# A change to a kernel

A Trainium2 kernel in raw Bass. Each change is traced through the code before it is run; then its result is given, and at the end why.

## The inputs

From the reference program:

~~~python
kernel_name = 'mk_decoder_preln_d2_seqx_r8_d50dd4'
~~~

The reference program's inputs, by name, type and shape:

~~~text
x: float32 [1, 1024, 128]
ctx_768: float32 [1, 6404, 96]
L0_attn_Wq: float32 [16, 128, 64]
L0_attn_Wk: float32 [16, 128, 64]
L0_attn_Wv: float32 [16, 128, 64]
L0_attn_Wp: float32 [1024, 128]
L0_attn_bp: float32 [128]
L0_xattn_Wq: float32 [128, 1024]
L0_xattn_Wk: float32 [96, 1024]
L0_xattn_Wv: float32 [96, 1024]
L0_xattn_Wo: float32 [1024, 128]
L0_xattn_bo: float32 [128]
L0_ffn_gate_w: float32 [128, 8]
L0_ffn_gate_b: float32 [8]
L0_ffn_sh_w1: float32 [128, 512]
L0_ffn_sh_b1: float32 [512]
L0_ffn_sh_w2: float32 [512, 128]
L0_ffn_sh_b2: float32 [128]
L0_ffn_ew1: float32 [8, 128, 512]
L0_ffn_eb1: float32 [8, 512]
L0_ffn_ew2: float32 [8, 512, 128]
L0_ffn_eb2: float32 [8, 128]
L1_attn_Wq: float32 [128, 128]
L1_attn_Wkv: float32 [128, 128]
L1_attn_Wout: float32 [128, 128]
L1_attn_bout: float32 [128]
L1_xattn_Wq: float32 [128, 512]
L1_xattn_Wk: float32 [96, 512]
L1_xattn_Wv: float32 [96, 512]
L1_xattn_Wo: float32 [512, 128]
L1_xattn_bo: float32 [128]
L1_ffn_Wg: float32 [128, 8]
L1_ffn_gamma: float32 [8, 128]
L1_ffn_beta: float32 [8, 128]
L1_ffn_W1: float32 [8, 128, 512]
L1_ffn_b1: float32 [8, 512]
L1_ffn_W2: float32 [8, 512, 128]
L1_ffn_b2: float32 [8, 128]
~~~

## The kernel

This version passes the check below. Parts that the changes do not touch are left out, as marked.

~~~python
from contextlib import ExitStack
import numpy as np
import concourse.bass as bass
from concourse import mybir
F32 = mybir.dt.float32
F32R = mybir.dt.float32r
ALU = mybir.AluOpType
ACT = mybir.ActivationFunctionType
AX = mybir.AxisListType
P = 128
N = 1024
D = 128
NT = N // P
# ... lines 14 to 16 left out
class Schedule:
    def __init__(self, keys, packed):
# ... lines 19 to 22 left out
        self.wide = wide = keys > N
        self.bufs = 6 if wide else 8
        self.groups = -(-self.tiles // 2)
        final = self.groups - 1
        self.alt = self.chunks - 4 if wide else 0
# ... lines 28 to 32 left out
        if wide:
            self.side[1][0, 0] = ("Q", 1)
            for c in self.order:
                first = min(g for (g, _), unit in zip(self.places[1], self.maxima[1]) if unit[2] == c)
                if first:
                    self.side[1][first - 1, 0] = ("K", c)
                else:
                    self.side[0][final - 1, 0] = ("K", c)
            for half, jobs in enumerate(([("V", c) for c in range(self.chunks)] + [("Q", 0)], [])):
                g = 2
                for job in [("D", 1 - half), ("YA", 1 - half), ("YB", 1 - half)] + jobs:
# ... lines 44 to 47 left out
        elif packed:
            for half in range(2):
                self.side[half] = {(2, 0): ("D", 1 - half), (2, 1): ("YA", 1 - half), (3, 0): ("YB", 1 - half),
                                   (3, 1): ("M", 1 - half)}
        else:
            self.side[0] = {(0, 0): ("Q", 0), (0, 1): ("K", 0), (1, 0): ("K", 1), (1, 1): ("D", 1), (2, 0): ("YA", 1),
                            (2, 1): ("YB", 1), (3, 0): ("Q", 1), (3, 1): ("M", 1)}
            self.side[1] = {(0, 0): ("V", 0), (1, 0): ("V", 1), (1, 1): ("D", 0), (2, 0): ("YA", 0), (2, 1): ("YB", 0),
# ... lines 56 to 82 left out
    def of_next(self, job):
        return job[0] in ("Q", "K", "V") or job == ("M", 0)
    def job(self, p, job, end=False):
        return len(self.lead) + p * len(self.jobs) + (self.jobs_at_end if end else self.jobs).index(job)
# ... lines 87 to 98 left out
class Pair:
    def __init__(self, p, par, hp):
        self.p, self.par, self.hp = p, par, hp
        self.first = isinstance(p, int) and p == 0
    def next(self):
        return Pair(self.p + 1, 1 - self.par, self.hp + self.par)
    def back(self):
        return Pair(self.p - 1, 1 - self.par, self.hp - (1 - self.par))
def pair_at(p):
    return Pair(p, p % 2, p // 2)
def over_pairs(eng, pairs, period):
    period(pair_at(0), False)
# ... lines 111 to 113 left out
    period(pair_at(pairs - 1), True)
def attention(nc, held, name, pairs, keys, X, ident, w, bias, xt, src=None, C=P, src_in=None, packed=None,
              scale=0.125):
    plan = Schedule(keys, packed is not None)
    TILES, CHUNKS, STEPS, ALT = plan.tiles, plan.chunks, plan.steps, plan.alt
    BUFS, GROUPS = plan.bufs, plan.groups
    ALT_KEYS = TILES * P - ALT * CHUNK
    ALT_END = keys - ALT * CHUNK
    with ExitStack() as ctx:
        def sb(n, shape, dt=F32):
            return ctx.enter_context(nc.sbuf_tensor(f"{name}_{n}", shape, dt))
        def sem(n):
            return held.enter_context(nc.semaphore(f"{name}_{n}"))
        if packed is None:
            if ALT:
                KHM, KLM = sb("KHM", [P, ALT * CHUNK], F32R), sb("KLM", [P, ALT * CHUNK], F32R)
            KHA = [sb(f"KHA{i}", [P, ALT_KEYS], F32R) for i in range(2)]
# ... lines 131 to 137 stand in the diff
            QS = [sb(f"QS{i}", [P, N], F32R) for i in range(2)]
        V = [sb(f"V{i}", [P, TILES, P]) for i in range(2)]
        PR = [sb(f"PR{i}", [P, 2, HALF]) for i in range(BUFS)]
        SH = [sb(f"SH{i}", [P, HALF], F32R) for i in range(2)]
        ONE = sb("ONE", [P, P], F32R)
        NM = sb("NM", [P, 4, 2, 64])
        MX = sb("MX", [P, 4, 2, plan.columns])
        OT = sb("OT", [P, HALF])
        RDEN = sb("RDEN", [P, 8])
        WO = sb("WO", [P, D])
        ones = sb("ones", [P, 2])
        BIAS = sb("BIAS", [P, D])
        def psum(n, banks):
            return ctx.enter_context(nc.psum_tensor(f"{name}_{n}", [P, 512 * banks], F32))
        S = [psum(f"S{i}", 2) for i in range(2)]
        XB = psum("XB", 2)
# ... lines 154 to 160 stand in the diff
        s_done, p_done, pv_done, evac = sem("s_done"), sem("p_done"), sem("pv_done"), sem("evac")
        summed, v_copied, v_made, v_taken = [sem(n) for n in ("summed", "v_copied", "v_made", "v_taken")]
        ROWS = [slice(0, 64), slice(64, 128)]
        LAST = pair_at(pairs - 1)
        FILLS = 5 + (4 if packed is None and TILES * P > keys else 0 if packed is None else 12)
        def high_parts(pair, job, end):
            if pair is None:
                return QK_LEAD.index(job) + 1
            return len(QK_LEAD) + pair.p * len(QK_JOBS) + (QK_END if end else QK_JOBS).index(job) + 1
        def number(pair, job, end):
            return plan.lead.index(job) if pair is None else plan.job(pair.p, job, end)
        def of_pair(pair, job):
            if pair is None:
                return pair_at(0)
            if plan.of_next(job):
# ... lines 176 to 182 stand in the diff
        def maxima_at(half, group, place, end):
            if end and half == 1:
                return []
            return [i for i, at in enumerate(plan.places[half]) if at == (group, place)]
        def steps_of(group):
            return range(2 * group, min(2 * group + 2, TILES))
        LEAD = [("side", ("Q", 0)), ("side", ("K", 0)), ("side", ("Q", 1)), ("V", 0)] if packed is None else []
        for c in range(CHUNKS):
            mine = [("max", i) for i, unit in enumerate(plan.maxima[0]) if unit[2] == c]
            LEAD += mine[:2]
# ... lines 193 to 198 stand in the diff
        plan.lead = [job for kind, job in LEAD if kind == "side"]
# ... lines 200 to 205 stand in the diff
            return KHM, KLM, c * CHUNK
        def q_at(par, half):
            return QH[2 * par + half], QL[2 * par + half]
        def lead_bank(i):
            return (XB, *S)[i % 3]
        with nc.Block() as block:
            @block.sync
            def _(sp):
                sp.dma_start(BIAS[:], bias.partition_broadcast(P)).then_inc(bias_in, 16)
                def load_q(p):
# ... lines 216 to 223 stand in the diff
                    for h in range(2):
                        rows = slice(64 * h, 64 * h + 24)
                        sp.dma_start(KS[pair.par][rows, :].bitcast(F32), packed["k"][2 * pair.p + h, :, :])\
                          .then_inc(kq_in[pair.par], 16)
                        sp.dma_start(QS[pair.par][rows, :].bitcast(F32), packed["q"][2 * pair.p + h, :, :])\
                          .then_inc(kq_in[pair.par], 16)
# ... lines 230 to 236 stand in the diff
                load_o(0)
                def period(pair, two_more):
                    if packed is not None:
                        if not pair.first:
                            sp.wait_ge(s_done, plan.step(pair.p, 0, 0))
                        load_packed(pair.next())
                    elif pair.first:
                        sp.wait_ge(side_done, plan.lead.index(("Q", 1)) + 1)
# ... lines 245 to 252 stand in the diff
                    if not pair.first:
                        sp.wait_ge(side_done, plan.job(pair.p, ("YB", 1)) + 1)
                        load_o(pair.p)
                    if packed is None and two_more:
                        if not plan.wide:
# ... lines 258 to 264 stand in the diff
                            sp.wait_ge(side_done, plan.job(pair.p, ("K", plan.order[-1])) + 1)
                            load_k(pair.p + 2)
                period(pair_at(0), True)
                if pairs > 4:
                    with sp.Fori(0, (pairs - 4) // 2) as it:
                        period(Pair(1 + 2 * it, 1, it), True)
                        period(Pair(2 + 2 * it, 0, it + 1), True)
                period(pair_at(pairs - 3), True)
                period(pair_at(pairs - 2), False)
                sp.wait_ge(side_done, plan.job(pairs - 1, ("YB", 1), True) + 1)
                load_o(pairs - 1)
            @block.gpsimd
            def _(pool):
# ... lines 278 to 293 left out
                if packed is not None:
                    for i in range(2):
                        fill(KS[i][:].bitcast(F32), 0.0)
                        fill(QS[i][:].bitcast(F32), 0.0)
                        fill(V[i][:], 0.0)
                        fill(V[i][:, :, 32:33], 1.0)
                        fill(V[i][:, :, 96:97], 1.0)
# ... lines 301 to 303 left out
                def add(pair, half, t):
# ... lines 305 to 310 left out
                    if t == 1:
                        if not pair.first:
                            if half == 0:
                                pool.wait_ge(side_done, plan.job(pair.p - 1, ("D", 0)) + 1)
                            else:
                                pool.wait_ge(side_done, plan.job(pair.p, ("D", 1)) + 1)
# ... lines 317 to 321 left out
                def copy_v(pair):
                    for h in range(2):
                        pool.tensor_copy(V[pair.par][:, :, 64 * h:64 * h + 8],
                                         packed["v"][:, :, bass.ds(16 * pair.p + 8 * h, 8)]).then_inc(v_copied, 1)
                if packed is not None:
                    copy_v(pair_at(0))
                def period(pair, end):
                    if packed is not None:
                        if not end:
                            if not pair.first:
                                pool.wait_ge(pv_done, plan.step(pair.p, 0, 0))
                            copy_v(pair.next())
                        return
                    for half in range(2):
                        for t in range(TILES):
                            add(pair, half, t)
                over_pairs(pool, pairs, period)
# ... lines 339 to 345 stand in the diff
                    act.wait_ge(side_done, n + 1)
                    if job[0] == "Q":
                        qh, _ = q_at(to.par, job[1])
                        act.activation(qh[:], SIDE[:], ACT.Copy, scale=scale).then_inc(side_act, 1)
                    elif job[0] == "K":
                        c, m = job[1], plan.chunk_keys(job[1])
                        kh, _, at = k_at(to.par, c)
                        if pair is not None and c < ALT:
                            act.wait_ge(s_done, plan.step(pair.p, 1, 4 * c + 3) + 1)
                        act.activation(kh[:, at:at + m], SIDE[:, 0:m], ACT.Copy).then_inc(side_act, 1)
                    else:
                        if not pair.first:
                            act.wait_ge(pv_done, plan.step(pair.p, 0, 0))
                        take_v(job[1], to, SIDE).then_inc(side_free, 1)
                def take_v(c, to, bank):
                    m = plan.chunk_keys(c)
                    whole, rest = divmod(m, P)
                    t0 = c * CHUNK // P
                    copy = act.activation(V[to.par][:, t0:t0 + whole, :],
                                          bank[:, 0:whole * P].rearrange("p (t e) -> p t e", e=P), ACT.Copy)
                    if rest:
                        copy = act.activation(V[to.par][0:rest, t0 + whole, :], bank[0:rest, whole * P:(whole + 1) * P],
                                              ACT.Copy)
                    return copy
                def take_output(pair, half, end):
                    act.wait_ge(pv_done, plan.step(pair.p, half, TILES - 1) + 1)
                    if half == 0:
                        act.wait_ge(side_done, plan.job(pair.p, ("YB", 1), end) + 1)
                    else:
                        act.wait_ge(side_done, plan.job(pair.p, ("YB", 0), end) + 1)
                    act.activation(OT[:], O[:], ACT.Copy).then_inc(evac, 1)
                def probabilities(pair, half, t):
                    u = half * TILES + t
                    g = plan.step(pair.p, half, t)
                    kp = plan.tile_keys(t)
                    act.wait_ge(s_done, g + 1)
                    if not (pair.first and u < BUFS):
                        act.wait_ge(pv_done, g - BUFS + 1)
                        if packed is None:
                            owner, was = (pair, u - BUFS) if u >= BUFS else (pair.back(), u - BUFS + STEPS)
                            n = plan.added(owner.p, *divmod(was, TILES))
                            act.wait_ge(summed, n)
                    act.activation(PR[u % BUFS][0:kp, :, :].rearrange("p h q -> p (h q)"), S[u % 2][0:kp, :], ACT.Exp)\
                       .then_inc(p_done, 1)
# ... lines 390 to 398 stand in the diff
                            for t in steps_of(group):
                                probabilities(pair, half, t)
                            for job in side_jobs(half, group, 0, end) + side_jobs(half, group, 1, end):
                                side(pair, job, end)
                            if group == 0:
                                if half:
                                    take_output(pair, 0, end)
                                elif not pair.first:
                                    take_output(pair.back(), 1, False)
                over_pairs(act, pairs, period)
                take_output(LAST, 1, True)
            @block.vector
            def _(dve):
                dve.wait_ge(bias_in, 16)
                dve.tensor_tensor(X[:], X[:], BIAS[:].unsqueeze(1).broadcast_to([P, NT, D]), ALU.add)\
                   .then_inc(bias_added, 1)
                def output(half, ps, h, n):
                    dve.wait_ge(side_free, n)
                    last = None
                    for t in range(4):
                        xt = X[:, 4 * half + t, :]
                        last = dve.scalar_tensor_tensor(xt, ps[:, t * D:(t + 1) * D], RDEN[:, 2 * t + h:2 * t + h + 1],
                                                        xt, ALU.mult, ALU.add)
                    last.then_inc(side_free, 1)
                def side(pair, job, end):
# ... lines 424 to 430 stand in the diff
                        dve.wait_ge(side_free, n)
                        dve.engine_nop().then_inc(side_free, 1)
                        return
                    dve.wait_ge(side_done, n + 1)
                    if kind == "Q":
                        qh, ql = q_at(to.par, job[1])
                        dve.wait_ge(side_act, high_parts(pair, job, end))
                        dve.scalar_tensor_tensor(ql[:], SIDE[:], scale, qh[:].bitcast(F32), ALU.mult, ALU.subtract)\
                           .then_inc(side_free, 1)
                    elif kind == "K":
                        m = plan.chunk_keys(job[1])
                        kh, kl, at = k_at(to.par, job[1])
# ... lines 443 to 445 left out
                    elif kind == "M":
                        dve.tensor_copy(SH[job[1]][:], SIDE[:]).then_inc(side_free, 1)
                    elif kind == "D":
                        dve.reciprocal(RDEN[:], SIDE[:, 0:8]).then_inc(side_free, 1)
                    else:
                        if pair.first:
                            dve.wait_ge(bias_added, 1)
                        output(job[1], SIDE, "YA YB".split().index(kind), n)
                def maximum(n, bank, unit):
                    q, tiles, _, column, _, m = unit
                    dve.wait_ge(x_done, n + 1)
                    dve.tensor_reduce(MX[:, q:q + tiles, :, column], bank[:].rearrange("p (h k) -> p h k", h=2)
# ... lines 458 to 463 left out
                for kind, job in LEAD:
                    if kind == "max":
                        maximum(job, lead_bank(job), plan.maxima[0][job])
                    elif kind == "side":
# ... lines 468 to 493 left out
            def _(pe):
# ... lines 495 to 499 left out
                            last = pe.matmul(SIDE[:, 2 * t:2 * t + 2], OT[:, q], ones[:], start=True, stop=True)
                            continue
                        for h in range(2):
                            last = pe.matmul(SIDE[:, 2 * t + h:2 * t + h + 1], SUM[half][:, h, q], ones[:, 0:1],
                                             start=True, stop=True)
                    return last
                def outputs(h):
                    last = None
                    for t in range(4):
                        last = pe.matmul(SIDE[:, t * D:(t + 1) * D], OT[ROWS[h], t * P:(t + 1) * P], WO[ROWS[h], :],
                                         start=True, stop=True)
                    return last
# ... lines 512 to 522 stand in the diff
                    kind = job[0]
                    n = number(pair, job, end)
                    to = of_pair(pair, job)
                    last = None
                    if pair is not None or n:
                        pe.wait_ge(side_free, n)
                    if absent(pair, job):
                        last = pe.matmul(SIDE[0:1, 0:1], ident[:, 0:1], ident[:, 0:1], start=True, stop=True)
                    elif kind == "Q":
                        pe.wait_ge(wq_in, 16 * (to.p + 1))
                        last = pe.matmul(SIDE[:], WQ[:], xt[:, job[1] * HALF:(job[1] + 1) * HALF], start=True, stop=True)
                    elif kind == "K":
                        c, m = job[1], plan.chunk_keys(job[1])
                        pe.wait_ge(wk_in, 16 * (to.p + 1))
                        last = pe.matmul(SIDE[:, 0:m], WK[0:C, :], src[0:C, c * CHUNK:c * CHUNK + m], start=True, stop=True)
                    elif kind == "V":
                        last = values(job[1], to, SIDE)
                    elif kind == "M":
                        pe.wait_ge(shift_ready, 1 if pair is None else 2 * to.p + job[1] + 1)
# ... lines 542 to 544 left out
                    elif kind == "D":
                        if packed is None:
                            pe.wait_ge(summed, plan.added(to.p, job[1], TILES - 1))
                        else:
                            pe.wait_ge(evac, 2 * to.p + job[1] + 1)
                        last = denominators(job[1])
                    else:
                        pe.wait_ge(evac, 2 * to.p + job[1] + 1)
                        pe.wait_ge(wo_in, 16 * (to.p + 1))
                        last = outputs("YA YB".split().index(kind))
                    last.then_inc(side_done, 1)
                def maximum(pair, half, bank, unit):
                    q, tiles, c, _, first, m = unit
                    last = None
                    for t in range(tiles):
                        for h in range(2):
                            out = bank[:, h * 512 + t * m:h * 512 + (t + 1) * m]
                            if packed is None:
                                qh, _ = q_at(pair.par, half)
                                kh, _, at = k_at(pair.par, c)
                                last = pe.matmul(out, qh[ROWS[h], (q + t) * P:(q + t + 1) * P],
                                                 kh[ROWS[h], at + first:at + first + m], start=True, stop=True)
                            else:
                                at = half * HALF + (q + t) * P
                                k = c * CHUNK + first
# ... lines 570 to 572 left out
                def next_maximum(pair, half, end, i):
                    unit = plan.maxima[half][i]
                    pe.wait_ge(x_free, plan.maximum(pair.p, half, i))
                    if half == 1 and packed is not None:
                        to = pair.next()
                        pe.wait_ge(kq_in[to.par], 64 * (to.hp + 1))
                    elif half == 1:
                        pe.wait_ge(side_free, plan.job(pair.p, ("K", unit[2])) + 1)
                    maximum(pair.next() if half else pair, 1 - half, XB, unit)
                def scores(pair, half, t, end):
                    u = half * TILES + t
                    g = plan.step(pair.p, half, t)
                    if t == 0:
                        if half:
                            pe.wait_ge(side_free, plan.job(pair.p, ("M", 1), end) + 1)
                        elif pair.first:
# ... lines 589 to 591 left out
                    if not (pair.first and u < 2):
# ... lines 593 to 601 left out
                    last = None
                    for i, (stat, mov) in enumerate(terms):
                        for h in range(2):
                            last = pe.matmul(S[u % 2][:, h * 512:(h + 1) * 512], stat[ROWS[h], :], mov[ROWS[h], :],
                                             start=i == 0, stop=i == len(terms) - 1)
                    last.then_inc(s_done, 1)
                def product(pair, half, t):
                    u = half * TILES + t
                    kp = plan.tile_keys(t)
                    if t == 0:
                        if half or not pair.first:
                            pe.wait_ge(evac, 2 * pair.p + half)
# ... lines 614 to 620 stand in the diff
                        last = pe.matmul(O[ROWS[h], :], V[pair.par][0:kp, t, ROWS[h]], PR[u % BUFS][0:kp, h, :],
                                         start=t == 0, stop=t == TILES - 1)
                    last.then_inc(pv_done, 1)
                pe.wait_ge(filled, FILLS)
                if src_in is not None:
                    pe.wait_ge(*src_in)
                if packed is not None:
                    pe.wait_ge(kq_in[0], 64)
# ... lines 629 to 638 stand in the diff
                        unit = plan.maxima[0][job]
                        if packed is None:
                            pe.wait_ge(side_free, plan.lead.index(("K", unit[2])) + 1)
                        maximum(pair_at(0), 0, lead_bank(job), unit)
                def period(pair, end):
                    for half in range(2):
                        for group in range(GROUPS):
                            def maxima(place):
                                for i in maxima_at(half, group, place, end):
                                    next_maximum(pair, half, end, i)
                            def sides(place):
                                for job in side_jobs(half, group, place, end):
                                    side(pair, job, end)
                            due = [(pair, half, t) for t in steps_of(group - 1)] if group else\
                                [(pair, 0, t) for t in steps_of(GROUPS - 1)] if half else\
                                [] if pair.first else [(pair.back(), 1, t) for t in steps_of(GROUPS - 1)]
# ... lines 655 to 658 left out
                            if plan.wide and group == GROUPS - 1:
# ... lines 660 to 676 left out
                pe.wait_ge(wo_in, 16 * pairs)
# ... lines 678 to 686 left out
def layer_norm(nc, sems, name, eps, src, XH, XT, ident, load=None):
    with ExitStack() as ctx:
        def sb(n, shape, dt=F32):
            return ctx.enter_context(nc.sbuf_tensor(f"{name}_{n}", shape, dt))
# ... lines 691 to 698 left out
        with nc.Block() as block:
# ... lines 700 to 705 left out
            def _(dve):
                if load is not None:
                    dve.wait_ge(sems.loaded, 16 * len(load))
                for t in range(NT):
                    dve.bn_stats(STATS[:, t, :], src[:, t, :]).then_inc(sems.stats, 1)
# ... lines 711 to 717 left out
                for t in range(NT):
                    dve.tensor_scalar(XH[:, t, :], src[:, t, :], MV[:, t, 0:1], RSTD[:, t:t + 1],
# ... lines 720 to 737 left out
def small_attention(nc, held, name, ready, X, XT, ident, const, scale):
    QUADS, HEADS, DH = 4, 4, 8
    PERIODS, GROUPS = 2 * QUADS, NT
    SHIFT_ROW, AHEAD = 3 * DH, 4
# ... lines 742 to 744 left out
    with ExitStack() as ctx:
        def sb(n, shape, dt=F32):
            return ctx.enter_context(nc.sbuf_tensor(f"{name}_{n}", shape, dt))
        def sem(n):
            return held.enter_context(nc.semaphore(f"{name}_{n}"))
# ... lines 750 to 753 left out
        Q, K = sb("Q", [P, N]), sb("K", [P, N])
# ... lines 755 to 757 left out
        V = sb("V", [P, NT, 16, 32])
# ... lines 759 to 765 left out
        O, SIDE = psum("O", 1), psum("SIDE", 1)
        filled, projected, turned, split, v_turned, v_copied, pick_in, picked, packed = [
            sem(n) for n in ("filled", "projected", "turned", "split", "v_turned", "v_copied", "pick_in", "picked", "packed")]
        lead_done, lead_free, x_done, x_free, shift_ready = [
            sem(n) for n in ("lead_done", "lead_free", "x_done", "x_free", "shift_ready")]
        side_done, side_free, evac, inverted = [sem(n) for n in ("side_done", "side_free", "evac", "inverted")]
        s_done, p_done, pv_done, bias_added = [sem(n) for n in ("s_done", "p_done", "pv_done", "bias_added")]
        QUARTER = [slice(32 * j, 32 * j + 32) for j in range(HEADS)]
# ... lines 774 to 776 left out
        for p in range(PERIODS):
# ... lines 778 to 783 left out
            elif p % 2 and p + 1 < PERIODS:
# ... lines 785 to 791 left out
        def units_of(p, g):
            first = (p * GROUPS + g + 1) * AHEAD
            return [k for k in range(first, first + AHEAD) if UNITS + k < PERIODS * UNITS]
        with nc.Block() as block:
            @block.gpsimd
            def _(pool):
                pool.memset(V[:], 1.0).then_inc(filled, 1)
                pool.memset(NM[:], 0.0).then_inc(filled, 1)
            @block.tensor
            def _(pe):
                def pick(terms, q, half, out):
                    rows = QUARTER[q]
                    for i, (which, parts) in enumerate(terms):
                        last = pe.matmul(out, PICK[rows, which * P:(which + 1) * P], parts[rows, halves(half)],
# ... lines 806 to 808 left out
                def scores(out, p, t, c, j):
                    q, half = divmod(p, 2)
                    rows = QUARTER[j]
                    at = half * HALF + t * P
                    return pe.matmul(out, QS[q % 2][rows, at:at + P], KS[q % 2][rows, c * CHUNK:(c + 1) * CHUNK],
                                     start=True, stop=True)
                def maximum(k):
# ... lines 816 to 818 left out
                    if (t, c, j) == (0, 0, 0):
                        if p % 2 == 0:
                            pe.wait_ge(side_free, number["Q0", p // 2] + 1)
                        elif p > 1:
                            pe.wait_ge(side_free, number["Q1", p // 2] + 1)
                    scores(XB[:, halves(k % 2)], p, t, c, j).then_inc(x_done, 1)
                def side(job):
# ... lines 826 to 835 left out
                    elif kind[0] == "K":
                        last = pick(KEYS, of, int(kind[1]), SIDE[:])
                    elif kind[0] == "Q":
                        last = pick(QUERIES, of, int(kind[1]), SIDE[:])
                    elif kind == "T":
# ... lines 841 to 843 left out
                    elif kind == "B":
                        for t in range(4):
                            last = pe.transpose(SIDE[:, t * P:(t + 1) * P], OQ[:, t * P:(t + 1) * P], ident[:])
                    else:
                        for t in range(4):
                            last = pe.matmul(SIDE[:, t * D:(t + 1) * D], OT[:, t * P:(t + 1) * P], WO[:, of // 2, :],
                                             start=True, stop=True)
                    last.then_inc(side_done, 1)
                def tiles(p, t):
# ... lines 853 to 856 left out
                    for pair in range(2):
                        if g:
                            pe.wait_ge(p_done, 2 * (g - 1) + pair + 1)
                        for h in range(2):
                            rows = QUARTER[2 * pair + h]
                            last = pe.matmul(S[pair][:, halves(h)], KS[q % 2][rows, t * P:(t + 1) * P],
                                             QS[q % 2][rows, halves(half)], start=True, stop=True)
                        last.then_inc(s_done, 1)
                def products(g):
# ... lines 866 to 869 left out
                    for j in range(HEADS):
                        last = pe.matmul(O[QUARTER[j], :], V[:, t, HEADS * (p // 2) + j, :], PR[g % 3][:, j, :],
# ... lines 872 to 874 left out
                for w, at in ((2, (XB, XB)), (3, (O, SIDE)), (0, (S[0], S[0])), (1, (S[1], S[1]))):
# ... lines 876 to 878 left out
                for half in range(2):
                    pe.wait_ge(turned, 3 * half + 3)
                    for t in range(4):
                        k = half * HALF + t * P
                        last = pe.transpose(XB[:, k:k + P], K[:, k:k + P], ident[:])
                    last.then_inc(v_turned, 1)
                pe.wait_ge(pick_in, 1)
                for half in range(2):
                    pe.wait_ge(split, 1 + half)
                    pe.wait_ge(turned, 7 if half == 0 else 11)
                    pick(KEYS, 0, half, (O, SIDE)[half][:]).then_inc(picked, 1)
# ... lines 890 to 923 left out
            def _(dve):
# ... lines 925 to 943 left out
                turn(K, 0, 0, XB[:, halves(0)], O[:])
                turn(K, 0, 1, XB[:, halves(1)], SIDE[:])
                low(KL, K, KH, 0, 1.0, 1)
                turn(Q, 1, 0, S[0][:, halves(0)], S[1][:, halves(0)])
                low(KL, K, KH, 1, 1.0, 2)
                turn(Q, 1, 1, S[0][:, halves(1)], S[1][:, halves(1)])
                low(QL, Q, QH, 0, scale, 3)
                low(QL, Q, QH, 1, scale, 4)
                dve.tensor_tensor(X[:], X[:], BIAS[:].unsqueeze(1).broadcast_to([P, NT, D]), ALU.add).then_inc(bias_added, 1)
# ... lines 953 to 969 left out
                def side(job):
# ... lines 971 to 977 left out
                    elif kind == "T":
# ... lines 979 to 984 left out
                    elif kind == "Y":
# ... lines 986 to 1010 left out
            def _(act):
# ... lines 1012 to 1015 left out
                def values(half):
                    act.wait_ge(v_turned, half + 1)
                    act.wait_ge(filled, 1)
                    act.activation(V[:, 4 * half:4 * half + 4, :, 0:DH].rearrange("p t h e -> p (t h) e"),
                                   XB[:, halves(half)].rearrange("p (h e) -> p h e", e=DH), ACT.Copy).then_inc(v_copied, 1)
                def keys(q, half, bank):
                    return act.activation(KS[q % 2][:, halves(half)], bank, ACT.Identity, bias=PICK_IN[:, 4 * P:])
                def queries(q, half, bank):
                    return act.activation(QS[q % 2][:, halves(half)], bank, ACT.Copy)
                act.wait_ge(*ready)
                act.activation(PICK[:], PICK_IN[:, 0:4 * P], ACT.Copy).then_inc(pick_in, 1)
                high(KH, K, 0, 1.0, 3)
                high(KH, K, 1, 1.0, 6)
                values(0)
                values(1)
                act.wait_ge(picked, 1)
                keys(0, 0, O[:]).then_inc(packed, 1)
                high(QH, Q, 0, scale, 10)
                act.wait_ge(picked, 2)
                keys(0, 1, SIDE[:]).then_inc(packed, 1)
                high(QH, Q, 1, scale, 14)
# ... lines 1037 to 1039 left out
                def side(job):
# ... lines 1041 to 1043 left out
                    if kind[0] == "K":
                        keys(of, int(kind[1]), SIDE[:]).then_inc(side_free, 1)
                    elif kind[0] == "Q":
                        queries(of, int(kind[1]), SIDE[:]).then_inc(side_free, 1)
                    elif kind == "B":
                        act.activation(OT[:], SIDE[:], ACT.Copy).then_inc(side_free, 1)
                def take_output(p):
# ... lines 1051 to 1053 left out
                    act.activation(OT[:], O[:], ACT.Copy).then_inc(evac, 1)
# ... lines 1055 to 1069 left out
def experts(nc, held, name, count, gated, X, XH, XT, ident, dram, func, normed, prefetch=None):
# ... lines 1071 to 1073 left out
    with ExitStack() as ctx:
        def sb(n, shape, dt=F32):
            return ctx.enter_context(nc.sbuf_tensor(f"{name}_{n}", shape, dt))
        def sem(n):
            return held.enter_context(nc.semaphore(f"{name}_{n}"))
# ... lines 1079 to 1081 left out
        B2 = sb("B2", [16, D])
        W1 = [sb(f"W1{i}", [P, F]) for i in range(2)]
        W2 = [sb(f"W2{i}", [P, KF, D]) for i in range(2)]
# ... lines 1085 to 1089 left out
        ACC = sb("ACC", [P, NT, D])
# ... lines 1091 to 1094 left out
        C = {n: sb(n, [P, NT]) for n in ("m", "neg", "den", "rden", "v1", "v2", "pos", "sum", "e", "w1", "w2")}
        UP = [ctx.enter_context(nc.psum_tensor(f"{name}_UP{i}", [P, 512], F32)) for i in range(4)]
        DN = [ctx.enter_context(nc.psum_tensor(f"{name}_DN{i}", [P, 512], F32)) for i in range(4)]
        const_in, logits, r, exp_done, turned, wt, b2_done, acc0 = [
            sem(n) for n in ("const_in", "logits", "r", "exp_done", "turned", "wt", "b2_done", "acc0")]
        w1_in = [sem(f"w1_in{i}") for i in range(2)]
        w2_in = [sem(f"w2_in{i}") for i in range(2)]
        up_done, h_done, dn_done, acc_done, xe_done, x_done = [
            sem(n) for n in ("up_done", "h_done", "dn_done", "acc_done", "xe_done", "x_done")]
# ... lines 1104 to 1111 left out
        with nc.Block() as block:
# ... lines 1113 to 1138 left out
            def _(pe):
# ... lines 1140 to 1155 left out
                def down(e, par, ep):
                    pe.wait_ge(h_done, 8 * e + 8)
                    pe.wait_ge(w2_in[par], 16 * (ep + 1))
                    for g in range(2):
                        if not isinstance(e, int) or e >= 2:
                            pe.wait_ge(acc_done, 2 * e + g - 3 + 4)
                        for j in range(4):
                            t = 4 * g + j
                            for k in range(KF):
                                last = pe.matmul(DN[2 * par + g][:, j * D:(j + 1) * D], H[par][:, k, t * P:(t + 1) * P],
# ... lines 1166 to 1174 left out
                for t in range(NT):
                    last = pe.matmul(DN[t // 4][:, t % 4 * D:(t % 4 + 1) * D], WT[0:count, t * P:(t + 1) * P],
# ... lines 1177 to 1186 left out
            def _(act):
# ... lines 1188 to 1190 left out
                else:
                    act.wait_ge(r, 12)
                    act.activation(C["e"][:], C["neg"][:], ACT.Exp).then_inc(exp_done, 1)
# ... lines 1194 to 1206 left out
            def _(dve):
# ... lines 1208 to 1225 left out
                def wide(c):
                    return c[:].unsqueeze(2).broadcast_to([P, NT, G])
                def pick(src, one, value):
                    then(dve.tensor_reduce(value[:], src[:], AX.X, ALU.max))
                    then(dve.tensor_tensor(R["eq"][:], src[:], wide(value), ALU.is_equal))
                    then(dve.tensor_tensor(R["eq"][:], R["eq"][:], REV[:], ALU.mult))
                    then(dve.tensor_reduce(C["pos"][:], R["eq"][:], AX.X, ALU.max))
                    then(dve.tensor_tensor(one[:], R["eq"][:], wide(C["pos"]), ALU.is_equal))
# ... lines 1234 to 1236 left out
                if normed is None:
                    then(dve.tensor_tensor(R["score"][:], lg, GB[:].unsqueeze(1).broadcast_to([P, NT, G]), ALU.add))
                    then(dve.tensor_reduce(C["m"][:], R["score"][:], AX.X, ALU.max))
                    then(dve.tensor_tensor(R["tmp"][:], R["score"][:], wide(C["m"]), ALU.subtract))
                    dve.wait_ge(exp_done, 1)
                    then(dve.tensor_reduce(C["den"][:], R["prob"][:], AX.X, ALU.add))
                    then(dve.reciprocal(C["rden"][:], C["den"][:]))
                    then(dve.tensor_tensor(R["score"][:], R["prob"][:], wide(C["rden"]), ALU.mult))
                    pick(R["score"], R["one1"], C["v1"])
                    then(dve.scalar_tensor_tensor(R["rest"][:], R["one1"][:], -2.0, R["score"][:], ALU.mult, ALU.add))
                    pick(R["rest"], R["one2"], C["v2"])
                    then(dve.tensor_tensor(C["sum"][:], C["v1"][:], C["v2"][:], ALU.add))
                    then(dve.tensor_scalar(C["sum"][:], C["sum"][:], 1e-9, None, ALU.add))
                    then(dve.reciprocal(C["rden"][:], C["sum"][:]))
                    then(dve.tensor_tensor(C["w1"][:], C["v1"][:], C["rden"][:], ALU.mult))
                    then(dve.tensor_tensor(C["w2"][:], C["v2"][:], C["rden"][:], ALU.mult))
                else:
                    then(dve.tensor_copy(R["score"][:], lg))
                    pick(R["score"], R["one1"], C["v1"])
                    then(dve.scalar_tensor_tensor(R["rest"][:], R["one1"][:], -3e38, R["score"][:], ALU.mult, ALU.add))
                    then(dve.tensor_reduce(C["v2"][:], R["rest"][:], AX.X, ALU.max))
                    then(dve.tensor_tensor(R["eq"][:], R["rest"][:], wide(C["v2"]), ALU.is_equal))
                    then(dve.tensor_tensor(R["eq"][:], R["eq"][:], REV[:], ALU.mult))
                    then(dve.tensor_tensor(C["neg"][:], C["v2"][:], C["v1"][:], ALU.subtract))
                    assert steps == 12
                    then(dve.tensor_reduce(C["pos"][:], R["eq"][:], AX.X, ALU.max))
                    then(dve.tensor_tensor(R["one2"][:], R["eq"][:], wide(C["pos"]), ALU.is_equal))
                    dve.wait_ge(exp_done, 1)
                    then(dve.tensor_scalar(C["den"][:], C["e"][:], 1.0, None, ALU.add))
                    then(dve.reciprocal(C["w1"][:], C["den"][:]))
                    then(dve.tensor_tensor(C["w2"][:], C["e"][:], C["w1"][:], ALU.mult))
                    then(dve.tensor_tensor(C["sum"][:], C["w1"][:], C["w2"][:], ALU.add))
                then(dve.tensor_tensor(R["one1"][:], R["one1"][:], wide(C["w1"]), ALU.mult))
                then(dve.tensor_tensor(R["one2"][:], R["one2"][:], wide(C["w2"]), ALU.mult))
# ... lines 1271 to 1274 left out
                for g in range(2):
                    dve.tensor_copy(ACC[:, 4 * g:4 * g + 4, :],
                                    DN[g][:].rearrange("p (t d) -> p t d", d=D)).then_inc(acc_done, 1)
# ... lines 1278 to 1280 left out
                else:
                    for t in range(NT):
                        last = dve.scalar_tensor_tensor(ACC[:, t, :], XH[:, t, :], C["sum"][:, t:t + 1], ACC[:, t, :],
# ... lines 1284 to 1289 left out
                def add(e, par, ep):
# ... lines 1291 to 1294 left out
                    for g in range(2):
                        dve.wait_ge(dn_done, 2 * e + g + 1)
                        for j in range(4):
                            t = 4 * g + j
                            last = dve.scalar_tensor_tensor(ACC[:, t, :], DN[2 * par + g][:, j * D:(j + 1) * D],
# ... lines 1300 to 1327 left out
def build(nc, a, out, stages=None):
    with ExitStack() as held, ExitStack() as ctx:
        norms = NormSemaphores(nc, held)
        def sb(n, shape, dt=F32):
            return ctx.enter_context(nc.sbuf_tensor(n, shape, dt))
        X = sb("X", [P, NT, D])
        XT = sb("XT", [P, N])
        ident = sb("ident", [P, P])
        def norm_only(name, **kw):
            with nc.sbuf_tensor(f"{name}_XH", [P, NT, D], F32) as XH:
# ... lines 1338 to 1341 left out
        on = (lambda s: stages is None or s in stages)
        ctx_in = load_context(nc, held, a["ctx"], CTX)
        norm_only("ln0", load=[(X[:], x_dram), (ident[:], a["ident"])])
        if on("a0"):
            attention(nc, held, "a0", 8, N, X, ident, [a[f"L0_attn_{n}"] for n in ("Wq", "Wk", "Wv", "Wp")],
                      a["L0_attn_bp"], XT, src=XT)
        if on("c0"):
            norm_only("ln1")
            attention(nc, held, "c0", 8, KEYS, X, ident, [a[f"L0_xattn_{n}"] for n in ("Wq", "Wk", "Wv", "Wo")],
                      a["L0_xattn_bo"], XT, src=CTX, C=a["ctx"].shape[0], src_in=ctx_in)
        const_in = held.enter_context(nc.semaphore("rotary_in"))
        with ExitStack() as middle:
            def part(n, shape, dt=F32):
                return middle.enter_context(nc.sbuf_tensor(n, shape, dt))
            const = dict(W=part("W", [P, 4, P]), cos=part("COS", [P, N]), sin=part("SIN", [P, N]),
                         pick=part("PICK", [P, 4 * P + 1]), wo=part("WO", [P, 4, D]), bias=part("BIAS", [P, D]))
            if on("f0"):
# ... lines 1359 to 1366 left out
                with nc.sbuf_tensor("XH", [P, NT, D], F32) as XH:
# ... lines 1368 to 1374 left out
        if on("c1"):
            norm_only("ln4")
            attention(nc, held, "c1", 4, KEYS, X, ident, [a[f"L1_xattn_{n}"] for n in ("Wq", "Wk", "Wv", "Wo")],
                      a["L1_xattn_bo"], XT, src=CTX, C=a["ctx"].shape[0], src_in=ctx_in)
        if on("f1"):
            XH = sb("XH_last", [P, NT, D])
            layer_norm(nc, norms, "ln5", 1e-5, X, XH, XT, ident)
            XH2, XT2 = sb("XH2", [P, NT, D]), sb("XT2", [P, N])
# ... lines 1383 to 1387 left out
def lay_out(x):
# ... lines 1389 to 1403 left out
    o["L0_attn_Wp"] = stacked(x["L0_attn_Wp"].reshape(E, 16, D).transpose(1, 0, 2))
    for n, h in (("L0", 16), ("L1", 8)):
        for m in ("Wq", "Wk", "Wv"):
            o[f"{n}_xattn_{m}"] = side_by_side(split(x[f"{n}_xattn_{m}"], h))
        o[f"{n}_xattn_Wo"] = stacked(x[f"{n}_xattn_Wo"].reshape(h, E, D))
# ... lines 1409 to 1413 left out
    def by_row_tiles(w):
        return w.reshape(w.shape[0], -1, P, D).transpose(0, 2, 1, 3)
# ... lines 1416 to 1422 left out
    o["L1_attn_Wout"] = np.zeros((4, 32, 4, D), f)
    o["L1_attn_Wout"][:, 0:8] = x["L1_attn_Wout"].reshape(4, 4, 8, D).transpose(1, 2, 0, 3)
    o["L1_attn_Wout"] = o["L1_attn_Wout"].reshape(P, 4, D)
# ... lines 1426 to 1444 left out
def kernel(**inputs):
# ... lines 1446 to 1451 left out
    out = nc.dram_tensor("out", (1, N, D), F32, kind="ExternalOutput").ap()
# ... lines 1453 to 1455 left out
~~~

## The check

Each version is built for the chip and then run in the instruction-level simulator with its race detector on. The run must end, and the outputs must be finite and agree with the reference within bounds. A version can fail by a data race, a semaphore race, a deadlock, NaN or inf, wrong values, a read of memory that it has not written, or a refusal by the build. The simulator fills memory that was never written with NaN and refuses most reads of bytes that still belong to an earlier tile.

## Change 1, to the kernel above

~~~diff
--- before.py
+++ after.py
@@ -131,7 +131,8 @@
             KLA = [sb(f"KLA{i}", [P, ALT_KEYS], F32R) for i in range(2)]
             QH = [sb(f"QH{i}", [P, HALF], F32R) for i in range(4)]
             QL = [sb(f"QL{i}", [P, HALF], F32R) for i in range(4)]
-            WQ, WK, WV = sb("WQ", [P, P]), sb("WK", [P, P]), sb("WV", [P, P])
+            WQ, WK = sb("WQ", [P, P]), sb("WK", [P, P])
+            WV = [sb(f"WV{i}", [P, P]) for i in range(2)]
             SUM = [sb(f"SUM{i}", [P, 2, HALF]) for i in range(2)]
         else:
             KS = [sb(f"KS{i}", [P, N], F32R) for i in range(2)]
@@ -154,7 +155,8 @@
         O = psum("O", 1)
         SIDE = psum("SIDE", 1)
         filled, bias_in, bias_added = sem("filled"), sem("bias_in"), sem("bias_added")
-        wq_in, wk_in, wv_in, wo_in = [sem(n) for n in ("wq_in", "wk_in", "wv_in", "wo_in")]
+        wq_in, wk_in, wo_in = [sem(n) for n in ("wq_in", "wk_in", "wo_in")]
+        wv_in = [sem(f"wv_in{i}") for i in range(2)]
         kq_in = [sem(f"kq_in{i}") for i in range(2)]
         side_done, side_act, side_free = sem("side_done"), sem("side_act"), sem("side_free")
         x_done, x_free, shift_ready = sem("x_done"), sem("x_free"), sem("shift_ready")
@@ -176,7 +178,9 @@
                 return pair.next()
             return pair.back() if job[0] in ("D", "YA", "YB") and job[1] == 1 else pair
         def absent(pair, job):
-            return pair is not None and pair.first and job[0] in ("D", "YA", "YB") and job[1] == 1
+            if pair is None or not pair.first:
+                return False
+            return job[0] in ("D", "YA", "YB") and job[1] == 1 or plan.wide and job[0] == "V"
         def side_jobs(half, group, place, end):
             job = plan.side[half].get((group, place))
             return [] if job is None or (end and plan.of_next(job)) else [job]
@@ -193,6 +197,8 @@
             if packed is None and c + 1 < CHUNKS:
                 LEAD += [("side", ("K", c + 1))]
             LEAD += mine[2:]
+            if plan.wide:
+                LEAD += [("V2", c)]
             if packed is None and c + 1 < CHUNKS:
                 LEAD += [("V", c + 1)]
         LEAD += [("side", ("M", 0))]
@@ -200,6 +206,8 @@
         QK_LEAD = [j for j in plan.lead if j[0] in "QK"]
         QK_JOBS = [j for j in plan.jobs if j[0] in "QK"]
         QK_END = [j for j in plan.jobs_at_end if j[0] in "QK"]
+        def lead_values(kind, c):
+            return [entry for entry in LEAD if entry[0] in ("V", "V2")].index((kind, c))
         def k_at(par, c):
             if c >= ALT:
                 return KHA[par], KLA[par], (c - ALT) * CHUNK
@@ -216,8 +224,8 @@
                     sp.dma_start(WQ[:], w[0][p, :, :]).then_inc(wq_in, 16)
                 def load_k(p):
                     sp.dma_start(WK[0:C, :], w[1][p, :, :]).then_inc(wk_in, 16)
-                def load_v(p):
-                    sp.dma_start(WV[0:C, :], w[2][p, :, :]).then_inc(wv_in, 16)
+                def load_v(p, par):
+                    sp.dma_start(WV[par][0:C, :], w[2][p, :, :]).then_inc(wv_in[par], 16)
                 def load_o(p):
                     sp.dma_start(WO[:], w[3][p, :, :]).then_inc(wo_in, 16)
                 def load_packed(pair):
@@ -230,7 +238,9 @@
                 if packed is None:
                     load_q(0)
                     load_k(0)
-                    load_v(0)
+                    load_v(0, 0)
+                    if plan.wide:
+                        load_v(1, 1)
                 else:
                     sp.wait_ge(filled, FILLS)
                     load_packed(pair_at(0))
@@ -245,8 +255,9 @@
                         load_q(1)
                         sp.wait_ge(side_done, plan.lead.index(("K", CHUNKS - 1)) + 1)
                         load_k(1)
-                        sp.wait_ge(v_made, CHUNKS)
-                        load_v(1)
+                        if not plan.wide:
+                            sp.wait_ge(v_made, CHUNKS)
+                            load_v(1, 1)
                     if packed is None and not plan.wide and two_more:
                         sp.wait_ge(side_done, plan.job(pair.p, ("K", CHUNKS - 1)) + 1)
                         load_k(pair.p + 2)
@@ -258,7 +269,7 @@
                             sp.wait_ge(side_done, plan.job(pair.p, ("Q", 1)) + 1)
                             load_q(pair.p + 2)
                         sp.wait_ge(side_done, plan.job(pair.p, ("V", CHUNKS - 1)) + 1)
-                        load_v(pair.p + 2)
+                        load_v(pair.p + 2, pair.par)
                         if plan.wide:
                             sp.wait_ge(side_done, plan.job(pair.p, ("Q", 1)) + 1)
                             load_q(pair.p + 2)
@@ -339,7 +350,7 @@
             @block.scalar
             def _(act):
                 def side(pair, job, end):
-                    if job[0] not in ("Q", "K", "V"):
+                    if job[0] not in ("Q", "K", "V") or absent(pair, job):
                         return
                     n = number(pair, job, end)
                     to = of_pair(pair, job)
@@ -390,9 +401,9 @@
                 for kind, job in LEAD:
                     if kind == "side":
                         side(None, job, False)
-                    elif kind == "V":
-                        act.wait_ge(v_made, job + 1)
-                        take_v(job, pair_at(0), O).then_inc(v_taken, 1)
+                    elif kind in ("V", "V2"):
+                        act.wait_ge(v_made, lead_values(kind, job) + 1)
+                        take_v(job, pair_at(int(kind == "V2")), O).then_inc(v_taken, 1)
                 def period(pair, end):
                     for half in range(2):
                         for group in range(GROUPS):
@@ -424,7 +435,7 @@
                     kind = job[0]
                     n = number(pair, job, end)
                     to = of_pair(pair, job)
-                    if kind == "V":
+                    if kind == "V" and not absent(pair, job):
                         return
                     if absent(pair, job):
                         dve.wait_ge(side_done, n + 1)
@@ -512,11 +523,11 @@
                 def values(c, to, bank):
                     m = plan.chunk_keys(c)
                     last = None
-                    pe.wait_ge(wv_in, 16 * (to.p + 1))
+                    pe.wait_ge(wv_in[to.par], 16 * (to.hp + 1))
                     for j in range(-(-m // P)):
                         rows = min(P, m - j * P)
                         k = c * CHUNK + j * P
-                        last = pe.matmul(bank[0:rows, j * P:(j + 1) * P], src[0:C, k:k + rows], WV[0:C, :],
+                        last = pe.matmul(bank[0:rows, j * P:(j + 1) * P], src[0:C, k:k + rows], WV[to.par][0:C, :],
                                          start=True, stop=True)
                     return last
                 def side(pair, job, end):
@@ -614,7 +625,7 @@
                         if packed is not None and half == 0:
                             pe.wait_ge(v_copied, 2 * (pair.p + 1))
                         if packed is None and half == 0 and pair.first:
-                            pe.wait_ge(v_taken, CHUNKS)
+                            pe.wait_ge(v_taken, (1 + plan.wide) * CHUNKS)
                     pe.wait_ge(p_done, plan.step(pair.p, half, t) + 1)
                     last = None
                     for h in range(2):
@@ -629,10 +640,11 @@
                 for kind, job in LEAD:
                     if kind == "side":
                         side(None, job, False)
-                    elif kind == "V":
-                        if job:
-                            pe.wait_ge(v_taken, job)
-                        values(job, pair_at(0), O).then_inc(v_made, 1)
+                    elif kind in ("V", "V2"):
+                        n = lead_values(kind, job)
+                        if n:
+                            pe.wait_ge(v_taken, n)
+                        values(job, pair_at(int(kind == "V2")), O).then_inc(v_made, 1)
                     else:
                         if job >= 3:
                             pe.wait_ge(x_free, job - 2)
~~~

### Trace

1. Hunks in order.
- SBUF: WV becomes two [128,128] F32 tensors, 512 B more per partition.
- Semaphores: `wv_in` becomes two, one per parity.
- `absent` becomes true also for V jobs of pair 0 when `plan.wide`.
- LEAD: in wide, `("V2", c)` is added after the maxima of chunk c.
- `lead_values`: the position among the V and V2 entries.
- Sync: `load_v(p, par)`. Wide loads pair 1's weights up front and drops the `v_made` wait. The steady load goes to `pair.par`.
- ACT: `side` skips absent jobs; its lead handles V2 into V[1] from bank O.
- DVE: absent V jobs take the nop path.
- PE: `values` uses `wv_in[to.par]` and `WV[to.par]`; the first product waits `(1 + plan.wide) * CHUNKS`; its lead handles V2.

2. Space and names. WV is indexed only in `load_v` and `values` as shown. The growth is 512 B. The wide total needs KEYS and CHUNK, which are left out. So a small doubt stays. Semaphores: the attention declares 23, now 24, in each of three calls. With the visible lists of the other stages the count stays below the 256 on the core, of which some are reserved.

3. Precedence in `absent`. `A and B or wide and V` groups as (A and B) or (wide and V). For pair None it returns False, so lead jobs are unaffected. For loop pairs `first` is False because p is not the int 0. Only pair 0 changes.

4. Weight values by parity. Does each V use its own weights? Wide: `load_v(0, 0)`, `load_v(1, 1)`. The lead V uses pair_at(0), par 0, hp 0, and waits wv_in[0] >= 16. V2 uses pair_at(1), par 1, hp 0, and waits wv_in[1] >= 16. Period 0 loads p=2 into WV[0]; the pair 1 V jobs have to = Pair(2,0,1) and wait wv_in[0] >= 32, the second load. Period 1 loads p=3 into WV[1]; pair 2's jobs wait wv_in[1] >= 32. In the loop, Pair(1+2it,1,it).next() has hp it+1, so the wait is 16*(it+2), and p=2+2it is load number it+2 of parity 0. The last loads, from period(pairs-3), are p=pairs-1 of parity 1. For pairs=4 the calls are periods 0, 1 (True), 2 (False), which load 2 and 3. All agree.

5. Can a load overwrite WV while it is being read? Loading p+2 into WV[par] replaces pair p's weights. Those were read in pair p-1's side jobs, or in the lead for p=0 and, in wide, p=1. The sync queue waits `side_done` at `plan.job(pair.p, ("V", CHUNKS - 1)) + 1`, a later PE matmul. The Trainium skill's tensor engine page states that matmuls complete in program order, so the earlier readers are finished. In wide pair 0 that job is the dummy matmul, which still executes `last.then_inc(side_done, 1)`, so the count arrives.

6. Do two increments blur a wait? On wv_in[0], load 2 is issued only after side_done from a PE instruction behind the wait for 16. On wv_in[1], load 3 follows pair 1's V job, behind the V2 wait. Each semaphore has one DMA in flight. Up front, loads 0 and 1 are together in flight but on different semaphores. The non-wide path loads p=1 after `v_made >= CHUNKS`, onto wv_in[1], and p=3 after pair 1's V job, so it is also ordered.

7. Lead order over bank O. With wide and chunks c=0,1,...: V0, V2 0, V1, V2 1, and so on. `lead_values` gives 0,1,2,3. PE for V2 0 waits v_taken >= 1, writes O and makes v_made 2. ACT waits v_made >= 2, copies to V[1] and makes v_taken 2. V1 waits 2. The final entry index is 2*CHUNKS-1, so v_taken ends at 2*CHUNKS. ACT and PE walk the same LEAD. The printed DVE branches act on max and side only, as V entries require; the remaining lines are left out. With these counts, a circular wait between ACT and PE over bank O would need ACT to reach entries in a different order from PE, and it does not.

8. First product. `pe.wait_ge(v_taken, (1 + plan.wide) * CHUNKS)` gives 2*CHUNKS in wide and CHUNKS otherwise. It covers both O as a bank that ACT has finished reading and V[1] for pair 1, since PE executes pair 1's products later. This replaces the ordering through pair 0's V jobs. Every tile of V[1] is written by chunk through `take_v`, including the partial rest. Products read only `V[pair.par][0:kp, t, ...]`. The pool fills precede PE's first matmul through `filled`, and v_made carries that to ACT.

9. V[1] lifetime. The next writer is pair 2's V jobs (for pair 3), where ACT waits `pv_done` at step(2,0,0), meaning pair 1's products are done. V[0] is rewritten in pair 1 behind pair 0's products. No early overwrite is found.

10. SIDE handshake in pair 0. At job number n PE waits side_free n, writes SIDE[0:1,0:1] and raises side_done to n+1. ACT returns before any wait. DVE takes `if absent(pair, job)`: it waits side_done n+1 and side_free n, and its nop makes side_free n+1. There is exactly one increment per job, formerly ACT's. The following Q 0 waits n+1. `side_act` counts only Q and K jobs through QK_JOBS, so `high_parts` does not move. The dummy write follows the previous reader's side_free, so no bank clash arises.

11. Can DVE now stall PE? It waits for the V dummy at its own place, where it formerly returned. PE's dummy needs only earlier side_free and PE's earlier work. D, YA and YB of half 1 use this same path in the groups just before. DVE's period loop is left out, so its position among maxima is unseen, but the `return` inside DVE `side` shows V jobs reached that function. Nothing printed closes a cycle.

12. Values of the result. V[1] holds src times pair 1's weights, the same product as before, only earlier. CTX is ready through `pe.wait_ge(*src_in)`. Dummy operands match the existing absent form, ident F32 into PSUM.

13. Weighing. No fault is found. Residual doubts are unseen KEYS for space and the unseen DVE loop. The riskiest new access is pair 1's products reading V[1] written in the lead. It is closed by `pe.wait_ge(v_taken, (1 + plan.wide) * CHUNKS)`. The forecast is a pass.

Verdict before the run: it passes the check (chance of passing: 88 in 100).

### Result

The version passed the check. It also gave the right result on a Trainium2 chip.

## Why change 1 passed

A near version failed with a semaphore race:

~~~text
SemaphoreRace: PE (I-10246) waits for semaphore $136 c0_wv_in >= 16, which can be met by SP (I-3354) (incremented it to 16) and also by SP (I-3355) (incremented it to 32): on hardware the wait may pass after either.
~~~

From that version to this one:

~~~diff
--- before.py
+++ after.py
@@ -156,5 +156,6 @@
         SIDE = psum("SIDE", 1)
         filled, bias_in, bias_added = sem("filled"), sem("bias_in"), sem("bias_added")
-        wq_in, wk_in, wv_in, wo_in = [sem(n) for n in ("wq_in", "wk_in", "wv_in", "wo_in")]
+        wq_in, wk_in, wo_in = [sem(n) for n in ("wq_in", "wk_in", "wo_in")]
+        wv_in = [sem(f"wv_in{i}") for i in range(2)]
         kq_in = [sem(f"kq_in{i}") for i in range(2)]
         side_done, side_act, side_free = sem("side_done"), sem("side_act"), sem("side_free")
@@ -225,5 +226,5 @@
                     sp.dma_start(WK[0:C, :], w[1][p, :, :]).then_inc(wk_in, 16)
                 def load_v(p, par):
-                    sp.dma_start(WV[par][0:C, :], w[2][p, :, :]).then_inc(wv_in, 16)
+                    sp.dma_start(WV[par][0:C, :], w[2][p, :, :]).then_inc(wv_in[par], 16)
                 def load_o(p):
                     sp.dma_start(WO[:], w[3][p, :, :]).then_inc(wo_in, 16)
@@ -523,5 +524,5 @@
                     m = plan.chunk_keys(c)
                     last = None
-                    pe.wait_ge(wv_in, 16 * (to.p + 1))
+                    pe.wait_ge(wv_in[to.par], 16 * (to.hp + 1))
                     for j in range(-(-m // P)):
                         rows = min(P, m - j * P)
~~~

The easiest place to break was the start of the wide calls. The lead now makes V for pair 0 and pair 1, so sync issues `load_v(0, 0)` and `load_v(1, 1)` with nothing between them.

The near version had both DMAs raise one `wv_in`. The message shows PE waiting for `c0_wv_in >= 16`, which SP (I-3354) raised to 16 and SP (I-3355) to 32, so pair 0's wait did not name its own load. The Trainium skill's DMA page gives the same rule: with two DMAs in flight on one semaphore, increments of the later one can fill the count while the earlier is not fully landed. PE could then read `WV[0]` too early.

Here `.then_inc(wv_in[par], 16)` and `pe.wait_ge(wv_in[to.par], 16 * (to.hp + 1))` give each buffer its own count. The next load of a parity waits for `side_done` of a later PE job, behind the matmuls that read that buffer, so one DMA per semaphore is in flight.

The passing kernel with a single `wv_in` was protected by `sp.wait_ge(v_made, CHUNKS)` before `load_v(1)`. The change drops that wait for wide calls.

Pair 1's early V is covered by `pe.wait_ge(v_taken, (1 + plan.wide) * CHUNKS)`.

The trace in hindsight. The forecast was right. Steps 4 and 6 decided it: they match each parity's load number to its wait, and find that the two loads issued together use different semaphores, exactly the point the near version lacked. Step 2 left the space total open, with CHUNK and KEYS unseen; the pass settles that the build fits. Step 11 left DVE's period loop unseen; the simulator run and the chip run both ended, which settles the doubt about a stall for these inputs. Step 7 relied partly on left-out DVE lead lines.

To carry over. When a load is moved earlier so that two DMAs can be in flight together, check that each has its own semaphore, that every wait on a shared one counts both, or that an intervening wait still separates them, and recount each wait against the loads of its own buffer.
